# A change to a kernel

A Trainium2 kernel in raw Bass. Each change is traced through the code before it is run; then its result is given, and at the end why.

## The inputs

From the reference program:

~~~python
kernel_name = 'mk_prb_d1_jaxref_r8_49c55d'
_drawn_inputs = setup_inputs
def setup_inputs(seed: int=0):
    np.random.seed(seed)
    _w = jnp.asarray
    def _L0_attn_setup():
        import jax, jax.numpy as jnp
        import numpy as np
        D_MODEL = 256
        HEADS = 16
        HEAD_DIM = D_MODEL // HEADS
        key = jax.random.key(seed)
        k1, k2, k3 = jax.random.split(key, 3)
        B, S = (1, 256)
        x = jax.random.normal(k1, (B, S, D_MODEL), dtype=jnp.float32)
        Wqkv_w = jax.random.normal(k2, (D_MODEL + 2 * HEAD_DIM, D_MODEL), dtype=jnp.float32) * D_MODEL ** (-0.5)
        Wqkv_b = jnp.zeros((D_MODEL + 2 * HEAD_DIM,), dtype=jnp.float32)
        out_w = jax.random.normal(k3, (D_MODEL, D_MODEL), dtype=jnp.float32) * D_MODEL ** (-0.5)
        out_b = jnp.zeros((D_MODEL,), dtype=jnp.float32)
        return {'x': x, 'Wqkv_w': Wqkv_w, 'Wqkv_b': Wqkv_b, 'out_w': out_w, 'out_b': out_b}
    _L0_attn_in = _L0_attn_setup()
    def _L0_ffn_setup():
        import jax, jax.numpy as jnp
        import numpy as np
        D_MODEL = 256
        FFN_HIDDEN = 256
        N_EXPERTS = 16
        TOP_K = 4
        key = jax.random.key(seed)
        k1, k2, k3, k4, k5 = jax.random.split(key, 5)
        scale = 1.0 / np.sqrt(D_MODEL)
        x = jax.random.normal(k1, (2, 512, D_MODEL), dtype=jnp.float32)
        w_router = jax.random.normal(k2, (N_EXPERTS, D_MODEL), dtype=jnp.float32) * scale
        w_gate = jax.random.normal(k3, (N_EXPERTS, D_MODEL, FFN_HIDDEN), dtype=jnp.float32) * scale
        w_up = jax.random.normal(k4, (N_EXPERTS, D_MODEL, FFN_HIDDEN), dtype=jnp.float32) * scale
        w_down = jax.random.normal(k5, (N_EXPERTS, FFN_HIDDEN, D_MODEL), dtype=jnp.float32) * (1.0 / np.sqrt(FFN_HIDDEN))
        return {'x': x, 'w_router': w_router, 'w_gate': w_gate, 'w_up': w_up, 'w_down': w_down}
    _L0_ffn_in = _L0_ffn_setup()
    _d = {'L0_attn_x': _L0_attn_in['x'], 'L0_attn_Wqkv_w': _L0_attn_in['Wqkv_w'], 'L0_attn_Wqkv_b': _L0_attn_in['Wqkv_b'], 'L0_attn_out_w': _L0_attn_in['out_w'], 'L0_attn_out_b': _L0_attn_in['out_b'], 'L0_ffn_w_router': _L0_ffn_in['w_router'], 'L0_ffn_w_gate': _L0_ffn_in['w_gate'], 'L0_ffn_w_up': _L0_ffn_in['w_up'], 'L0_ffn_w_down': _L0_ffn_in['w_down']}
    _x0 = _d['L0_attn_x']
    _d['L0_attn_x'] = jax.random.normal(jax.random.fold_in(jax.random.key(seed), 1), (8, 256, 256), dtype=_x0.dtype)
    del _x0
    return _d
def setup_inputs(seed=0):
    import zlib
    import numpy as np
    out = dict(_drawn_inputs(seed))
    spreads = {'L0_attn_Wqkv_b': (0.0, 0.1), 'L0_attn_out_b': (0.0, 0.1)}
    factors = {}
    for name, (base, spread) in spreads.items():
        noise = np.random.default_rng([zlib.crc32(name.encode()), seed]).standard_normal(out[name].shape)
        drawn = base * np.exp(spread * noise) if base else spread * noise
        out[name] = jnp.asarray(drawn.astype(out[name].dtype))
    for name, factor in factors.items():
        out[name] = (out[name] * factor).astype(out[name].dtype)
    return out
~~~

## The kernel

This version passes the check below. Parts that the changes do not touch are left out, as marked.

~~~python
from contextlib import ExitStack
import concourse.bass as bass
from concourse import mybir
ALU = mybir.AluOpType
ACT = mybir.ActivationFunctionType
AX = mybir.AxisListType
F32 = mybir.dt.float32
F32R = mybir.dt.float32r
BF16 = mybir.dt.bfloat16
I32 = mybir.dt.int32
U32 = mybir.dt.uint32
P = 128
TOP_K = 4
LN_EPS = 1e-5
MASKED = -1e30
class Steps:
    def __init__(self, eng, sem):
        self.eng, self.sem, self.n = eng, sem, 0
    def __call__(self, ins):
        self.n += 1
        ins.then_inc(self.sem, 1)
        self.eng.wait_ge(self.sem, self.n)
def attention_and_experts(nc, x, wqkv, bqkv, wout, bout, wrouter, wgate, wup, wdown, out):
    B, S, D = x.shape
    E, _, F = wgate.shape
    T = B * S
    NT = T // P
    HD = (wqkv.shape[0] - D) // 2
    H = D // HD
    KC = D // P
    FC = F // P
    GT = 4
    NG = NT // GT
    GW = GT * P
    NQ = H // 4
    RING = 4
    MT = -(-((T * TOP_K + E * (P - 1)) // P) // RING) * RING
    NOROW = T * TOP_K
    assert (D, S, F, HD, E, KC, FC) == (2 * P, 2 * P, 2 * P, 16, 16, 2, 2) and T & (T - 1) == 0
    VW = 32
    QSCALE = float(HD) ** -0.5
    x_rows = x.rearrange("b s d -> (b s) d")
    out_rows = out.rearrange("b s d -> (b s) d")
    xn_d = nc.dram_tensor("xn_d", (T, D), F32).ap()
    q_d = nc.dram_tensor("q_d", (2, D, T), F32).ap()
    k_d = nc.dram_tensor("k_d", (2, HD, T), F32).ap()
    slots_d = nc.dram_tensor("slots_d", (P * MT, 1), I32).ap()
    y_d = nc.dram_tensor("y_d", (TOP_K * T, D), F32).ap()
    with ExitStack() as ctx:
        def sb(name, shape, dt=F32):
            return ctx.enter_context(nc.sbuf_tensor(name, shape, dt))
        def sem(name):
            return ctx.enter_context(nc.semaphore(name))
        bank = ctx.enter_context(nc.psum_tensor("bank", [P, 8, 512], F32))
        wgu = sb("wgu", [P, E * KC, 2 * F])
        wdn = sb("wdn", [P, E * FC, D])
# ... lines 57 to 96 left out
        PADT = NT // 2
        scan_t = sb("scan_t", [P, 2, PADT + NT, E])
        PADE = E // 2
# ... lines 100 to 110 left out
        tile_e = sb("tile_e", [1, MT], I32)
# ... lines 112 to 117 left out
        WORK = 32 * 256
        with nc.sbuf_tensor("early", [P, WORK], F32) as early:
            pass
        with nc.sbuf_tensor("qs", [P, 2, H, S], F32R) as qs:
            pass
        late = sb("late", [P, WORK])
        def carve(region, spans, at=0):
            found = []
            for n in spans:
                found.append(region[:, at:at + n])
                at += n
            assert at <= WORK
            return found
# ... lines 131 to 153 left out
        experts_in = sem("experts_in")
# ... lines 155 to 191 left out
        rows_ready = sem("rows_ready")
# ... lines 193 to 215 left out
        gathered = [sem(f"gathered{r}") for r in range(RING)]
        y_sent = [sem(f"y_sent{r}") for r in range(RING)]
        xgT_ps = sem("xgT_ps")
        xgT_ready = sem("xgT_ready")
        gu_ps = sem("gu_ps")
        silu_ready = sem("silu_ready")
        h_ready = sem("h_ready")
        hT_ps = sem("hT_ps")
        hT_ready = sem("hT_ready")
        dn_ps = sem("dn_ps")
        y_ready = sem("y_ready")
# ... lines 227 to 230 left out
        N_W = 10
        N_EXP = 12
        block = ctx.enter_context(nc.Block())
        @block.sync
        def _(sp):
# ... lines 236 to 262 left out
            sp.wait_ge(list_init, 1)
            sp.dma_start(slots_d.rearrange("(p j) a -> p (j a)", p=P), put_row[:, 0:MT]).then_inc(init_stored, 16)
            sp.wait_ge(k_stored, 32 * NG)
            for r in range(4):
# ... lines 267 to 271 left out
            def load_q(b, buf, half):
                hs = slice(half * H // 2, (half + 1) * H // 2)
                for r in range(4):
                    src = q_d[r % 2].rearrange("(h d) t -> d h t", d=HD)[:, hs, bass.ds(b * S, S)]
                    sp.dma_start(qs[16 * r:16 * r + 16, buf, hs, :].bitcast(F32), src).then_inc(q_in[buf][half], 16)
            def load_m(b, buf):
                sp.wait_ge(mtl_ready, b + 1)
                for a in range(2):
                    sp.dma_start(qs[64 + a:65 + a, buf, :, :].bitcast(F32), mt[:, buf, a, :].bitcast(F32)).then_inc(m_in[buf], 16)
            def load_next(b, buf):
                sp.wait_ge(s_ps, 12 * (b - 2) + 6)
                load_q(b, buf, 0)
                sp.wait_ge(s_ps, 12 * (b - 2) + 12)
                load_q(b, buf, 1)
# ... lines 286 to 295 left out
            for b in range(2):
                sp.wait_ge(scattered[b], 16 * TOP_K * NT // 2)
            sp.dma_start(put_row[:, 0:MT], slots_d.rearrange("(p j) a -> p (j a)", p=P)).then_inc(list_in, 16)
            for r in range(RING):
                sp.wait_ge(y_sent[r], 16 * (MT // RING))
            def load_y(t, buf):
                sp.dma_start(yc[:, buf], y_d.rearrange("(k t) d -> t k d", k=TOP_K)[bass.ds(t * P, P)]
                             ).then_inc(y_in[buf], 16)
            def store_out(t, buf):
                sp.wait_ge(added, t + 1)
                sp.dma_start(out_rows[bass.ds(t * P, P), :], oc[:, buf]).then_inc(out_sent[buf], 16)
            load_y(0, 0)
            load_y(1, 1)
# ... lines 309 to 317 left out
        def _(pool):
# ... lines 319 to 328 left out
            const(pool.memset(below[:], 1.0))
            const(pool.affine_select(out=mask_q[:], in_=mask_q[:], compare_op=ALU.is_ge, fill=MASKED, base=0,
                               pattern=[[0, 2], [-1, P]], channel_multiplier=1))
            const(pool.affine_select(out=mask_k[:], in_=mask_k[:], compare_op=ALU.is_ge, fill=MASKED, base=0,
                               pattern=[[0, 4], [1, P]], channel_multiplier=-1))
            const(pool.affine_select(out=below[:], in_=below[:], compare_op=ALU.is_ge, fill=0.0, base=-1,
                               pattern=[[1, P]], channel_multiplier=-1))
            const(pool.memset(ones_b[:], 1.0))
# ... lines 337 to 342 left out
            const(pool.memset(scan_e[:], 0.0))
            const(pool.iota(iota_e[:], [[1, E]], base=0, channel_multiplier=0,
                      allow_small_or_imprecise_dtypes=True))
            const(pool.iota(row_of[:], [[P, NT], [T, TOP_K]], base=0, channel_multiplier=1))
            const(pool.iota(tile_no[:], [[1, MT]], base=0, channel_multiplier=0,
                      allow_small_or_imprecise_dtypes=True))
            pool.iota(put_row[:], [[0, MT + RING]], base=NOROW, channel_multiplier=0).then_inc(list_init, 1)
            pool.wait_ge(w_in, 16 * N_W)
            for t in range(NT):
                pool.wait_ge(xn_ready, t + 1)
                pool.tensor_tensor(xs[:, t, :], xs[:, t, :], bo[:, :], ALU.add).then_inc(xb_ready, 1)
            def copy_kv(b, buf):
                if not isinstance(b, int) or b:
                    pool.wait_ge(kv_ready, b * 2)
                pool.wait_ge(k_all_in, 64)
                pool.tensor_copy(ks[0:64, buf, :], k_all[0:64, bass.ds(b * S, S)]).then_inc(kv_ready, 1)
                pool.wait_ge(kv_ready, b * 2 + 1)
                pool.tensor_copy(vs[:, buf], v_all[:, bass.ds(b * 2, 2), :]).then_inc(kv_ready, 1)
            pool.wait_ge(vrT_ps, NG)
            pool.wait_ge(q_stored, 32 * NG)
# ... lines 363 to 373 left out
            pool.wait_ge(route_ready, 1)
            last_slot = pool.to_reg(P * MT - 1)
            def copied(sem, value):
                pool.wait_ge(sem, value)
                pool.sem_inc(pool_gate, 1)
            def scatter_slots(t, buf, used):
                if used is not None:
                    pool.wait_ge(route_ready, 1)
                    pool.wait_ge(scattered[buf], used)
                pool.tensor_copy(scat_to[:, buf, :], slot_i[:, bass.ds(t, 1), :]).then_inc(scat_copied, 1)
                pool.tensor_copy(scat_val[:, buf, :], row_of[:, bass.ds(t, 1), :]).then_inc(scat_copied, 1)
                for k in range(TOP_K):
                    if k == 0:
                        copied(scat_copied, t * 2 + 2)
                    pool.indirect_dma_start(
                        slots_d, bass.IndirectOffsetOnAxis(ap=scat_to[:, buf, k:k + 1], axis=0),
                        scat_val[:, buf, k:k + 1], None, bounds_check=last_slot, oob_is_err=False,
                    ).then_inc(scattered[buf], 16)
            for u in range(2):
                scatter_slots(u, u, None)
            with pool.Fori(1, B) as b:
                for u in range(2):
                    scatter_slots(b * 2 + u, u, b * (16 * TOP_K))
            with pool.Fori(1, B // 2) as i:
                for u in range(2):
                    b = i * 2 + u
                    pool.wait_ge(k_all_in, 64)
                    pool.wait_ge(pv_ps, (b - 1) * NQ)
                    copy_kv(b, u)
            pool.wait_ge(kv_ready, 2 * B)
            pool.wait_ge(rows_ready, 1)
            last_row = pool.to_reg(T - 1)
            last_out = pool.to_reg(T * TOP_K - 1)
            pool.wait_ge(s_ps, 12 * B)
            def gather(j, r, wait):
                if wait:
                    pool.wait_ge(rows_ready, 1)
                    pool.wait_ge(xgT_ps, j - RING + 1)
                pool.tensor_copy(get_now[:, r:r + 1], get_row[:, bass.ds(j, 1)]).then_inc(now_ready, 1)
                copied(now_ready, j + 1)
                pool.indirect_dma_start(
                    xg[:, r, :], None, xn_d, bass.IndirectOffsetOnAxis(ap=get_now[:, r:r + 1], axis=0),
                    bounds_check=last_row, oob_is_err=False).then_inc(gathered[r], 16)
            def send(j, r):
                pool.wait_ge(rows_ready, 1)
                pool.wait_ge(y_ready, j + 1)
                pool.tensor_copy(put_now[:, r:r + 1], put_row[:, bass.ds(j, 1)]).then_inc(put_ready, 1)
                copied(put_ready, j + 1)
                pool.indirect_dma_start(
                    y_d, bass.IndirectOffsetOnAxis(ap=put_now[:, r:r + 1], axis=0), ys[:, r, :], None,
                    bounds_check=last_out, oob_is_err=False).then_inc(y_sent[r], 16)
            AHEAD = RING - 1
            for j in range(AHEAD):
                gather(j, j, False)
            for u in range(RING):
                gather(u + AHEAD, (u + AHEAD) % RING, u + AHEAD >= RING)
                send(u, u)
            with pool.Fori(1, MT // RING) as i:
                for u in range(RING):
                    gather(i * RING + u + AHEAD, (u + AHEAD) % RING, True)
                    send(i * RING + u, u)
            for r in range(RING):
                pool.wait_ge(gathered[r], 16 * (MT // RING + (r < AHEAD)))
        @block.tensor
        def _(pe):
            pe.wait_ge(masks, 4)
            pe.wait_ge(w_in, 16 * N_W)
            for c in range(KC):
                for m in range(KC):
                    last = pe.transpose(bank[:, 6, c * D + m * P:c * D + (m + 1) * P],
                                        wq_nat[:, m, c * P:(c + 1) * P], ident[:, :])
            last.then_inc(w_ps, 1)
            for c in range(KC):
                last = pe.transpose(bank[:, 5, c * 48:(c + 1) * 48], wvrk_nat[0:48, c * P:(c + 1) * P],
                                    ident[0:48, 0:48])
            last.then_inc(w_ps, 1)
# ... lines 450 to 454 left out
            def transpose_x(g):
                if g:
                    pe.wait_ge(xT_act, g)
                    pe.wait_ge(xT_dve, g)
                for u in range(GT):
                    pe.wait_ge(xn_ready, GT * g + u + 1)
                    for c in range(KC):
                        t = pe.transpose(bank[:, c, u * P:(u + 1) * P], xn[:, g % 2, u, c * P:(c + 1) * P],
                                         ident[:, :])
                        if u == GT - 1:
                            t.then_inc(xT_ps, 1)
# ... lines 466 to 499 left out
            flat = chosen[:].rearrange("p t e -> p (t e)")
            pe.matmul(bank[:, 6, 0:NT * E], below[:, :], flat, start=True, stop=True).then_inc(place_ps, 1)
            pe.matmul(bank[:, 7, 0:NT * E], ones_b[:, :], flat, start=True, stop=True).then_inc(place_ps, 1)
            def scores_for_max(b, buf, n):
                pair, qt = n // 2, n % 2
                if n == 0:
                    pe.wait_ge(q_in[buf][0], 64 * (b // 2 + 1) if isinstance(b, int) else (b - buf) * 32 + 64)
                if n == 8:
                    pe.wait_ge(q_in[buf][1], 64 * (b // 2 + 1) if isinstance(b, int) else (b - buf) * 32 + 64)
                if not (isinstance(b, int) and b == 0 and n < 2):
                    pe.wait_ge(max_done, b * 16 + (n - 1))
                A = bank[:, n % 2, :]
                for k in range(2):
                    pe.matmul(A[:, k * S:(k + 1) * S], qs[:, buf, 2 * pair + k, qt * P:(qt + 1) * P],
                              k_all[:, bass.ds(b * S, S)], start=(k == 0), stop=True, skip_group_check=True)
                diag = A.rearrange("p (k t) -> p k t", k=2)[:, :, qt * P:(qt + 1) * P]
                pe.matmul(diag, ident_b[:, :], mask_q[:], start=False, stop=True,
                          skip_group_check=True).then_inc(p1_ps, 1)
            def transpose_max(b, buf):
                pe.wait_ge(max_done, b * 16 + 16)
                for qt in range(2):
                    t = pe.transpose(bank[0:H, 7, qt * P:(qt + 1) * P], nmax[:, buf, qt, :], ident[:, :])
                t.then_inc(mt_ps, 1)
            def scores(b, buf, q, r):
# ... lines 524 to 526 left out
                A = bank[:, 2 + n % 2, :]
# ... lines 528 to 551 left out
            def context(b, buf, qt):
                if qt == 0:
                    pe.wait_ge(ct_ready, b * NQ + NQ)
                if not (isinstance(b, int) and b == 0 and qt == 0):
                    pe.wait_ge(ctx_ready, b * 2 + qt)
                for q in range(NQ):
                    t = pe.transpose(bank[:, 6, q * P:(q + 1) * P], ct[:, buf, q, qt * P:(qt + 1) * P],
                                     ident[:, :])
                t.then_inc(c_ps, 1)
            def transpose_context(b, qt):
                pe.wait_ge(ctx_ready, b * 2 + (qt + 1))
                for c in range(KC):
                    t = pe.transpose(bank[:, 7, c * P:(c + 1) * P], ctx_n[:, c * P:(c + 1) * P], ident[:, :])
                t.then_inc(t_ps, 1)
            def project_out(b, qt):
                pe.wait_ge(cxt_ready, b * 2 + (qt + 1))
                for c in range(KC):
                    mm = pe.matmul(bank[:, 7, 0:D], cxt[:, c, :], woT[:, c, :], start=(c == 0),
                                   stop=(c == KC - 1))
                mm.then_inc(o_ps, 1)
            def batch(b, buf, first=False, ahead=True):
                pe.wait_ge(m_in[buf], 32 * (b // 2 + 1) if isinstance(b, int) else (b - buf) * 16 + 32)
                pe.wait_ge(kv_ready, b * 2 + 2)
                other = 1 - buf
                n = 0
                for q in range(NQ):
                    if not first:
                        if q == 1:
                            context(b - 1, other, 0)
                        if q == 2:
                            project_out(b - 1, 0)
                    scores(b, buf, q, 0)
                    scores(b, buf, q, 1)
                    if ahead:
                        for _ in range([3, 3, 4, 0][q]):
                            scores_for_max(b + 1, other, n)
                            n += 1
                    if not first and q == 2:
                        context(b - 1, other, 1)
                    if q:
                        weigh_v(b, buf, q - 1)
                    elif not first:
                        weigh_v(b - 1, other, NQ - 1)
                    if not first and q == 3:
                        if ahead:
                            pe.wait_ge(mtl_ready, b + 2)
                        else:
                            pe.wait_ge(o_added, b * 2 - 1)
                        transpose_context(b - 1, 1)
                    scores(b, buf, q, 2)
                    if ahead:
                        for _ in range([3, 3, 0, 0][q]):
                            scores_for_max(b + 1, other, n)
                            n += 1
                    if not first and q == 1:
                        pe.wait_ge(mtl_ready, b + 1)
                        if not (isinstance(b, int) and b == 1):
                            pe.wait_ge(o_added, b * 2 - 2)
                        transpose_context(b - 1, 0)
                    if q == 2 and ahead:
                        if first:
                            pe.wait_ge(mtl_ready, 1)
                        else:
                            pe.wait_ge(o_added, b * 2 - 1)
                        transpose_max(b + 1, other)
                    if not first and q == 3:
                        project_out(b - 1, 1)
            pe.wait_ge(masks, 16)
# ... lines 620 to 624 left out
            transpose_max(0, 0)
            batch(0, 0, first=True)
            batch(1, 1)
            with pe.Fori(1, B // 2 - 1) as i:
                batch(i * 2, 0)
                batch(i * 2 + 1, 1)
            batch(B - 2, 0)
            batch(B - 1, 1, ahead=False)
            weigh_v(B - 1, 1, NQ - 1)
            context(B - 1, 1, 0)
            pe.wait_ge(o_added, 2 * B - 2)
            transpose_context(B - 1, 0)
            project_out(B - 1, 0)
            context(B - 1, 1, 1)
            pe.wait_ge(o_added, 2 * B - 1)
            transpose_context(B - 1, 1)
            project_out(B - 1, 1)
            pe.wait_ge(experts_in, 16 * N_EXP)
            pe.wait_ge(tile_e_ready, 1)
            pe.wait_ge(exp_done, 12 * B)
            pe.wait_ge(ct_ready, NQ * B)
            def tile_xT(j, r, last_read):
                pe.wait_ge(gathered[r], last_read)
                if not (isinstance(j, int) and j == 0):
                    pe.wait_ge(xgT_ready, j)
                for c in range(KC):
                    t = pe.transpose(bank[:, 0, c * P:(c + 1) * P], xg[:, r, c * P:(c + 1) * P], ident[:, :])
                t.then_inc(xgT_ps, 1)
            def tile_gate_up(j, buf):
                e = pe.value_load(tile_e[0:1, bass.ds(j, 1)], min_val=0, max_val=E - 1)
                pe.wait_ge(xgT_ready, j + 1)
                if not (isinstance(j, int) and j < 2):
                    pe.wait_ge(h_ready, j - 1)
                for c in range(KC):
                    mm = pe.matmul(bank[:, 1 + buf, :], xT[:, buf, c, :],
                                   wgu[:, bass.ds(e * KC + c, 1), :], start=(c == 0), stop=(c == KC - 1))
                mm.then_inc(gu_ps, 1)
            def tile_hT(j, buf):
                pe.wait_ge(h_ready, j + 1)
                if not (isinstance(j, int) and j == 0):
                    pe.wait_ge(hT_ready, j)
                for c in range(FC):
                    t = pe.transpose(bank[:, 3, c * P:(c + 1) * P], hh[:, buf, c * P:(c + 1) * P], ident[:, :])
                t.then_inc(hT_ps, 1)
            def tile_down(j, buf):
                e = pe.value_load(tile_e[0:1, bass.ds(j, 1)], min_val=0, max_val=E - 1)
                pe.wait_ge(hT_ready, j + 1)
                if not (isinstance(j, int) and j < 2):
                    pe.wait_ge(y_ready, j - 1)
                for c in range(FC):
                    mm = pe.matmul(bank[:, 4 + buf, 0:D], hT[:, buf, c, :],
                                   wdn[:, bass.ds(e * FC + c, 1), :], start=(c == 0), stop=(c == FC - 1))
                mm.then_inc(dn_ps, 1)
            def tiles(base, turn, first):
                for u in range(RING):
                    j = base + u
                    tile_gate_up(j, u % 2)
                    tile_xT(j + 1, (u + 1) % RING, turn * 16 + (32 if u == RING - 1 else 16))
                    if not (first and u == 0):
                        tile_down(j - 1, (u + 1) % 2)
                    tile_hT(j, u % 2)
            tile_xT(0, 0, 16)
            tiles(0, 0, True)
            with pe.Fori(1, MT // RING) as i:
                tiles(i * RING, i, False)
            tile_down(MT - 1, 1)
        @block.scalar
        def _(act):
            for c4 in range(4):
                es = slice(c4 * E // 4, (c4 + 1) * E // 4)
                gs = slice(es.start * KC, es.stop * KC)
                act.dma_start(wgu[:, gs, 0:F], wgate[es].rearrange("e (c p) f -> p (e c) f", p=P)
                              ).then_inc(experts_in, 16)
                act.dma_start(wgu[:, gs, F:2 * F], wup[es].rearrange("e (c p) f -> p (e c) f", p=P)
                              ).then_inc(experts_in, 16)
                act.dma_start(wdn[:, gs, :], wdown[es].rearrange("e (c p) f -> p (e c) f", p=P)
                              ).then_inc(experts_in, 16)
            act.wait_ge(w_in, 16 * N_W)
            act.wait_ge(w_ps, 2)
            act.activation(wqT[:].rearrange("p c e -> p (c e)"), bank[:, 6, :], ACT.Copy,
                           scale=QSCALE).then_inc(w_act, 1)
            act.activation(wvrkT[:].rearrange("p c e -> p (c e)"), bank[:, 5, 0:KC * 48],
                           ACT.Copy).then_inc(w_act, 1)
            act.wait_ge(var_ready, 1)
            act.activation(std0[:, :], var_e[:, :], ACT.Sqrt).then_inc(std_ready, 1)
            for g in range(NG):
                act.wait_ge(xT_ps, 2 * g + 1)
                if g >= 2:
                    act.wait_ge(proj_ps, 3 * (g - 1))
                act.activation(xnT[:, g % 2, 0, :], bank[:, 0, :], ACT.Copy).then_inc(xT_act, 1)
                act.wait_ge(proj_ps, 3 * g + 1)
                if g:
# ... lines 717 to 723 left out
                if g:
                    act.wait_ge(q_stored, 32 * g)
                else:
                    act.wait_ge(w_ps, 3)
                    act.wait_ge(w_dve, 2)
# ... lines 729 to 734 left out
            def exp_scores(b, n):
                act.wait_ge(s_ps, b * 12 + (n + 1))
                if not (isinstance(b, int) and b == 0 and n < 6):
                    act.wait_ge(pv_ps, b * NQ + (n // 3 - 1))
                act.activation(pt[:, n % 6, :], bank[:, 2 + n % 2, :], ACT.Exp).then_inc(exp_done, 1)
            def keep_context(b, buf, q):
                act.wait_ge(pv_ps, b * NQ + (q + 1))
                if not (isinstance(b, int) and b < 2):
                    act.wait_ge(c_ps, b * 2 - 2)
                act.activation(ct[:, buf, q, :], bank[:, 4 + q % 2, 0:S], ACT.Copy).then_inc(ct_ready, 1)
            def keep_cxt(b, qt):
                act.wait_ge(t_ps, b * 2 + (qt + 1))
                if not (isinstance(b, int) and b == 0 and qt == 0):
                    act.wait_ge(o_ps, b * 2 + qt)
                act.activation(cxt[:].rearrange("p c t -> p (c t)"), bank[:, 7, 0:D], ACT.Copy
                               ).then_inc(cxt_ready, 1)
            def keep_max(b, buf):
                act.wait_ge(mt_ps, b + 1)
                act.activation(mt[:, buf, 0, :], bank[0:H, 7, 0:S], ACT.Copy).then_inc(mth_ready, 1)
            def batch(b, buf, first=False, ahead=True):
                other = 1 - buf
                for q in range(NQ):
                    if q == 2 and not first:
                        keep_cxt(b - 1, 0)
                    exp_scores(b, 3 * q)
                    exp_scores(b, 3 * q + 1)
                    if q:
                        keep_context(b, buf, q - 1)
                    elif not first:
                        keep_context(b - 1, other, NQ - 1)
                    if q == 3 and not first:
                        keep_cxt(b - 1, 1)
                    exp_scores(b, 3 * q + 2)
                    if q == 2 and ahead:
                        keep_max(b + 1, other)
            keep_max(0, 0)
            act.wait_ge(tile_e_ready, 1)
            batch(0, 0, first=True)
            batch(1, 1)
            with act.Fori(1, B // 2 - 1) as i:
                batch(i * 2, 0)
                batch(i * 2 + 1, 1)
            batch(B - 2, 0)
            batch(B - 1, 1, ahead=False)
            keep_context(B - 1, 1, NQ - 1)
            keep_cxt(B - 1, 0)
            keep_cxt(B - 1, 1)
            def tile_silu(j, buf):
                act.wait_ge(gu_ps, j + 1)
                if not (isinstance(j, int) and j < 2):
                    act.wait_ge(h_ready, j - 1)
                act.activation(sg[:, buf, :], bank[:, 1 + buf, 0:F], ACT.Silu).then_inc(silu_ready, 1)
            def tile_xT(j, buf):
                act.wait_ge(xgT_ps, j + 1)
                if not (isinstance(j, int) and j < 2):
                    act.wait_ge(gu_ps, j - 1)
                act.activation(xT[:, buf].rearrange("p c t -> p (c t)"), bank[:, 0, 0:D], ACT.Copy
                               ).then_inc(xgT_ready, 1)
            def tile_y(j, r, sent):
                act.wait_ge(dn_ps, j + 1)
                if sent is not None:
                    act.wait_ge(y_sent[r], sent)
                act.activation(ys[:, r, :], bank[:, 4 + r % 2, 0:D], ACT.Copy).then_inc(y_ready, 1)
            def tiles(base, turn, first):
                for u in range(RING):
                    j = base + u
                    tile_silu(j, u % 2)
                    tile_xT(j + 1, (u + 1) % 2)
                    if first:
                        if u:
                            tile_y(j - 1, u - 1, None)
                    elif u == 0:
                        if isinstance(turn, int) and turn == 1:
                            tile_y(j - 1, RING - 1, None)
                        else:
                            tile_y(j - 1, RING - 1, turn * 16 - 16)
                    else:
                        tile_y(j - 1, u - 1, turn * 16)
            tile_xT(0, 0)
            tiles(0, 0, True)
            tiles(RING, 1, False)
            with act.Fori(2, MT // RING) as i:
                tiles(i * RING, i, False)
            tile_y(MT - 1, RING - 1, 16 * (MT // RING - 1))
        @block.vector
        def _(dve):
            ln = Steps(dve, dve_ln)
            for t in range(NT):
                dve.wait_ge(x_in[t // GT], 16)
                last = dve.bn_stats(stats[:, t, :], xs[:, t, :])
            ln(last)
            for t in range(NT):
                last = dve.bn_aggr(mv[:, t, :], stats[:, t, :])
            ln(last)
            dve.tensor_scalar(var_e[:, :], mv[:, :, 1], LN_EPS, None, ALU.add).then_inc(var_ready, 1)
            dve.wait_ge(std_ready, 1)
            ln(dve.reciprocal(rstd[:, :], std0[:, :]))
            ln(dve.tensor_tensor(rstd[:, :], rstd[:, :], var_e[:, :], ALU.mult))
            ln(dve.tensor_tensor(rstd[:, :], rstd[:, :], std0[:, :], ALU.add))
            ln(dve.tensor_scalar(rstd[:, :], rstd[:, :], 0.5, None, ALU.mult))
            ln(dve.reciprocal(rstd[:, :], rstd[:, :]))
            def normalise(g):
                if g >= 2:
                    dve.wait_ge(xT_ps, 2 * (g - 1))
                    dve.wait_ge(xn_stored[g % 2], 16 * (g // 2))
                for u in range(GT):
                    t = g * GT + u
                    dve.tensor_scalar(xn[:, g % 2, u, :], xs[:, t, :], mv[:, t, 0:1], rstd[:, t:t + 1],
                                      ALU.subtract, ALU.mult).then_inc(xn_ready, 1)
            normalise(0)
            dve.wait_ge(w_ps, 3)
            dve.tensor_copy(woT[:].rearrange("p c e -> p (c e)"), bank[:, 7, :]).then_inc(w_dve, 1)
            dve.tensor_scalar(bq_s[:, :], bq[:, :], QSCALE, None, ALU.mult).then_inc(w_dve, 1)
            dve.wait_ge(w_dve, 2)
            dve.wait_ge(masks, 15)
# ... lines 850 to 871 left out
            def over_e(ap):
                return ap.unsqueeze(2).to_broadcast([P, NT, E])
            rt(dve.tensor_reduce(rowstat[:, :], logits[:], AX.X, ALU.max))
            dve.tensor_tensor(logits[:], logits[:], over_e(rowstat[:, :]), ALU.subtract).then_inc(shifted, 1)
# ... lines 876 to 926 left out
            rt(dve.tensor_copy(slot_i[:], slot_f[:]))
            rt(dve.tensor_scalar(slot_p[:], slot_i[:], P - 1, None, ALU.bitwise_and))
            rt(dve.tensor_scalar(slot_i[:], slot_i[:], P.bit_length() - 1, None, ALU.logical_shift_right))
            rt(dve.tensor_copy(slot_pf[:], slot_p[:]))
            rt(dve.tensor_copy(slot_f[:], slot_i[:]))
            rt(dve.scalar_tensor_tensor(out=slot_f[:], in0=slot_pf[:], scalar=float(MT), in1=slot_f[:],
                                        op0=ALU.mult, op1=ALU.add))
            dve.tensor_copy(slot_i[:], slot_f[:]).then_inc(route_ready, 1)
            rt(dve.tensor_tensor(tile_ge, tile_no[:].unsqueeze(2).to_broadcast([1, MT, E]),
                                 end[0:1].unsqueeze(1).to_broadcast([1, MT, E]), ALU.is_ge))
            rt(dve.tensor_reduce(tile_ef[:], tile_ge, AX.X, ALU.add))
            dve.tensor_scalar(tile_e[:], tile_ef[:], float(E - 1), None, ALU.min).then_inc(tile_e_ready, 1)
            def row_max(b, buf, n):
                pair, qt = n // 2, n % 2
                dve.wait_ge(p1_ps, b * 16 + (n + 1))
                A = bank[:, n % 2, :].rearrange("p (k t) -> p k t", k=2)
                dve.tensor_reduce(nmax[:, buf, qt, 2 * pair:2 * pair + 2], A[:, :, 0:(qt + 1) * P], AX.X, ALU.max,
                                  negate=True).then_inc(max_done, 1)
            def split_max(b, buf):
                dve.wait_ge(mth_ready, b + 1)
                dve.tensor_tensor(mt[:, buf, 1, :], bank[0:H, 7, 0:S], mt[:, buf, 0, :].bitcast(F32),
                                  ALU.subtract).then_inc(mtl_ready, 1)
            def normalise_context(b, qt):
                dve.wait_ge(c_ps, b * 2 + (qt + 1))
                c = bank[:, 6, :].rearrange("p (h v) -> p h v", h=H)
                dve.reciprocal(rden[:, qt, :], c[:, :, HD]).then_inc(rden_ready, 1)
                dve.wait_ge(rden_ready, b * 2 + (qt + 1))
                if not (isinstance(b, int) and b == 0 and qt == 0):
                    dve.wait_ge(t_ps, b * 2 + qt)
                dve.tensor_tensor(ctx_n[:].rearrange("p (h v) -> p h v", h=H), c[:, :, 0:HD],
                                  rden[:, qt, :].unsqueeze(2).to_broadcast([P, H, HD]), ALU.mult
                                  ).then_inc(ctx_ready, 1)
            def add_out(b, qt):
                dve.wait_ge(o_ps, b * 2 + (qt + 1))
                tile = xs[:, bass.ds(b * 2 + qt, 1), :].rearrange("p a d -> p (a d)")
                dve.tensor_tensor(tile, tile, bank[:, 7, 0:D], ALU.add).then_inc(o_added, 1)
            def batch(b, buf, first=False, ahead=True):
                other = 1 - buf
                def maxima(a, z):
                    if ahead:
                        for n in range(a, z):
                            row_max(b + 1, other, n)
                maxima(0, 6)
                if not first:
                    normalise_context(b - 1, 0)
                maxima(6, 12)
                if not first:
                    add_out(b - 1, 0)
                maxima(12, 16)
                if not first:
                    normalise_context(b - 1, 1)
                if ahead:
                    split_max(b + 1, other)
                if not first:
                    add_out(b - 1, 1)
            for n in range(16):
                row_max(0, 0, n)
            split_max(0, 0)
            dve.wait_ge(xb_ready, NT)
            batch(0, 0, first=True)
            batch(1, 1)
            with dve.Fori(1, B // 2 - 1) as i:
                batch(i * 2, 0)
                batch(i * 2 + 1, 1)
            batch(B - 2, 0)
            batch(B - 1, 1, ahead=False)
            for qt in range(2):
                normalise_context(B - 1, qt)
                add_out(B - 1, qt)
            dve.wait_ge(list_in, 16)
            dve.tensor_scalar(get_row[:, :], put_row[:, :], T - 1, None, ALU.bitwise_and).then_inc(rows_ready, 1)
            def tile_h(j, buf):
                dve.wait_ge(silu_ready, j + 1)
                if not (isinstance(j, int) and j < 2):
                    dve.wait_ge(hT_ps, j - 1)
                dve.tensor_tensor(hh[:, buf, :], sg[:, buf, :], bank[:, 1 + buf, F:2 * F], ALU.mult
                                  ).then_inc(h_ready, 1)
            def tile_hT(j, buf):
                dve.wait_ge(hT_ps, j + 1)
                if not (isinstance(j, int) and j < 2):
                    dve.wait_ge(dn_ps, j - 1)
                dve.tensor_copy(hT[:, buf].rearrange("p c t -> p (c t)"), bank[:, 3, 0:F]).then_inc(hT_ready, 1)
            def tiles(base):
                for u in range(RING):
                    tile_h(base + u, u % 2)
                    tile_hT(base + u, u % 2)
            tiles(0)
            with dve.Fori(1, MT // RING) as i:
                tiles(i * RING)
            def combine(t, buf, came, gone):
                dve.wait_ge(y_in[buf], came)
                if gone is not None:
                    dve.wait_ge(out_sent[buf], gone)
                for k in range(TOP_K):
                    prev = xs[:, bass.ds(t, 1), :].rearrange("p a d -> p (a d)") if k == 0 else oc[:, buf]
                    if k:
                        dve.wait_ge(combined, t * (TOP_K - 1) + k)
                    step = dve.scalar_tensor_tensor(
                        out=oc[:, buf], in0=yc[:, buf, k, :],
                        scalar=coef[:, bass.ds(t, 1), k:k + 1].rearrange("p a b -> p (a b)"),
                        in1=prev, op0=ALU.mult, op1=ALU.add)
                    step.then_inc(added if k == TOP_K - 1 else combined, 1)
            for u in range(2):
                combine(u, u, 16, None)
            with dve.Fori(1, NT // 2) as i:
                for u in range(2):
                    combine(i * 2 + u, u, i * 16 + 16, i * 16)
_INS = ['L0_attn_x', 'L0_attn_Wqkv_w', 'L0_attn_Wqkv_b', 'L0_attn_out_w', 'L0_attn_out_b',
        'L0_ffn_w_router', 'L0_ffn_w_gate', 'L0_ffn_w_up', 'L0_ffn_w_down']
_OUTS = [((8, 256, 256), 'float32')]
def kernel(**inputs):
# ... lines 1038 to 1040 left out
    from concourse.bass_utils import run_bass_kernel_spmd as _run
    nc = _bacc.Bacc("TRN2", target_bir_lowering=False, num_devices=1)
    arrays, args = {}, []
    for name in _INS:
        a = _np.ascontiguousarray(inputs[name])
        arrays[f"in_{name}_dram"] = a
        args.append(nc.dram_tensor(f"in_{name}_dram", a.shape, _mybir.dt.from_np(a.dtype), kind="ExternalInput").ap())
    for i, (shape, dtype) in enumerate(_OUTS):
        dt = _mybir.dt.from_np(_np.dtype(dtype))
        args.append(nc.dram_tensor(f"out_{i}_dram", shape, dt, kind="ExternalOutput").ap())
    attention_and_experts(nc, *args)
    r = _run(nc, [arrays], core_ids=[0])
    return r.results[0]["out_0_dram"]
~~~

## The check

Each version is built for the chip and then run in the instruction-level simulator with its race detector on. The run must end, and the outputs must be finite and agree with the reference within bounds. A version can fail by a data race, a semaphore race, a deadlock, NaN or inf, wrong values, a read of memory that it has not written, or a refusal by the build. The simulator fills memory that was never written with NaN and refuses most reads of bytes that still belong to an earlier tile.

## Change 1, to the kernel above

~~~diff
--- before.py
+++ after.py
@@ -407,7 +407,6 @@
             pool.wait_ge(s_ps, 12 * B)
             def gather(j, r, wait):
                 if wait:
-                    pool.wait_ge(rows_ready, 1)
                     pool.wait_ge(xgT_ps, j - RING + 1)
                 pool.tensor_copy(get_now[:, r:r + 1], get_row[:, bass.ds(j, 1)]).then_inc(now_ready, 1)
                 copied(now_ready, j + 1)
@@ -415,7 +414,6 @@
                     xg[:, r, :], None, xn_d, bass.IndirectOffsetOnAxis(ap=get_now[:, r:r + 1], axis=0),
                     bounds_check=last_row, oob_is_err=False).then_inc(gathered[r], 16)
             def send(j, r):
-                pool.wait_ge(rows_ready, 1)
                 pool.wait_ge(y_ready, j + 1)
                 pool.tensor_copy(put_now[:, r:r + 1], put_row[:, bass.ds(j, 1)]).then_inc(put_ready, 1)
                 copied(put_ready, j + 1)
@@ -423,15 +421,18 @@
                     y_d, bass.IndirectOffsetOnAxis(ap=put_now[:, r:r + 1], axis=0), ys[:, r, :], None,
                     bounds_check=last_out, oob_is_err=False).then_inc(y_sent[r], 16)
             AHEAD = RING - 1
+            def tiles(base, first):
+                for u in range(RING):
+                    gather(base + u + AHEAD, (u + AHEAD) % RING, not (first and u == 0))
+                    if not (first and u < 2):
+                        send(base + u - 2, (u - 2) % RING)
             for j in range(AHEAD):
                 gather(j, j, False)
-            for u in range(RING):
-                gather(u + AHEAD, (u + AHEAD) % RING, u + AHEAD >= RING)
-                send(u, u)
+            tiles(0, True)
             with pool.Fori(1, MT // RING) as i:
-                for u in range(RING):
-                    gather(i * RING + u + AHEAD, (u + AHEAD) % RING, True)
-                    send(i * RING + u, u)
+                tiles(i * RING, False)
+            for u in range(2):
+                send(MT - 2 + u, RING - 2 + u)
             for r in range(RING):
                 pool.wait_ge(gathered[r], 16 * (MT // RING + (r < AHEAD)))
         @block.tensor
@@ -643,62 +644,52 @@
             pe.wait_ge(tile_e_ready, 1)
             pe.wait_ge(exp_done, 12 * B)
             pe.wait_ge(ct_ready, NQ * B)
-            def tile_xT(j, r, last_read):
-                pe.wait_ge(gathered[r], last_read)
-                if not (isinstance(j, int) and j == 0):
-                    pe.wait_ge(xgT_ready, j)
+            def tile_xT(j, r, came):
+                pe.wait_ge(gathered[r], came)
                 for c in range(KC):
                     t = pe.transpose(bank[:, 0, c * P:(c + 1) * P], xg[:, r, c * P:(c + 1) * P], ident[:, :])
                 t.then_inc(xgT_ps, 1)
-            def tile_gate_up(j, buf):
-                e = pe.value_load(tile_e[0:1, bass.ds(j, 1)], min_val=0, max_val=E - 1)
+            def expert(j):
+                return pe.value_load(tile_e[0:1, bass.ds(j, 1)], min_val=0, max_val=E - 1)
+            def tile_gate_up(j, buf, e):
                 pe.wait_ge(xgT_ready, j + 1)
-                if not (isinstance(j, int) and j < 2):
-                    pe.wait_ge(h_ready, j - 1)
                 for c in range(KC):
                     mm = pe.matmul(bank[:, 1 + buf, :], xT[:, buf, c, :],
                                    wgu[:, bass.ds(e * KC + c, 1), :], start=(c == 0), stop=(c == KC - 1))
                 mm.then_inc(gu_ps, 1)
             def tile_hT(j, buf):
                 pe.wait_ge(h_ready, j + 1)
-                if not (isinstance(j, int) and j == 0):
-                    pe.wait_ge(hT_ready, j)
                 for c in range(FC):
                     t = pe.transpose(bank[:, 3, c * P:(c + 1) * P], hh[:, buf, c * P:(c + 1) * P], ident[:, :])
                 t.then_inc(hT_ps, 1)
-            def tile_down(j, buf):
-                e = pe.value_load(tile_e[0:1, bass.ds(j, 1)], min_val=0, max_val=E - 1)
+            def tile_down(j, buf, e):
                 pe.wait_ge(hT_ready, j + 1)
-                if not (isinstance(j, int) and j < 2):
-                    pe.wait_ge(y_ready, j - 1)
                 for c in range(FC):
                     mm = pe.matmul(bank[:, 4 + buf, 0:D], hT[:, buf, c, :],
                                    wdn[:, bass.ds(e * FC + c, 1), :], start=(c == 0), stop=(c == FC - 1))
                 mm.then_inc(dn_ps, 1)
             def tiles(base, turn, first):
+                es = {}
                 for u in range(RING):
                     j = base + u
-                    tile_gate_up(j, u % 2)
+                    es[u] = expert(j)
+                    tile_gate_up(j, u % 2, es[u])
+                    if not (first and u < 2) and u < 2:
+                        es[u - 2] = expert(j - 2)
                     tile_xT(j + 1, (u + 1) % RING, turn * 16 + (32 if u == RING - 1 else 16))
+                    if not (first and u < 2):
+                        tile_down(j - 2, u % 2, es[u - 2])
                     if not (first and u == 0):
-                        tile_down(j - 1, (u + 1) % 2)
-                    tile_hT(j, u % 2)
+                        tile_hT(j - 1, (u + 1) % 2)
             tile_xT(0, 0, 16)
             tiles(0, 0, True)
             with pe.Fori(1, MT // RING) as i:
                 tiles(i * RING, i, False)
-            tile_down(MT - 1, 1)
+            tile_down(MT - 2, 0, expert(MT - 2))
+            tile_hT(MT - 1, 1)
+            tile_down(MT - 1, 1, expert(MT - 1))
         @block.scalar
         def _(act):
-            for c4 in range(4):
-                es = slice(c4 * E // 4, (c4 + 1) * E // 4)
-                gs = slice(es.start * KC, es.stop * KC)
-                act.dma_start(wgu[:, gs, 0:F], wgate[es].rearrange("e (c p) f -> p (e c) f", p=P)
-                              ).then_inc(experts_in, 16)
-                act.dma_start(wgu[:, gs, F:2 * F], wup[es].rearrange("e (c p) f -> p (e c) f", p=P)
-                              ).then_inc(experts_in, 16)
-                act.dma_start(wdn[:, gs, :], wdown[es].rearrange("e (c p) f -> p (e c) f", p=P)
-                              ).then_inc(experts_in, 16)
             act.wait_ge(w_in, 16 * N_W)
             act.wait_ge(w_ps, 2)
             act.activation(wqT[:].rearrange("p c e -> p (c e)"), bank[:, 6, :], ACT.Copy,
@@ -767,6 +758,15 @@
                     exp_scores(b, 3 * q + 2)
                     if q == 2 and ahead:
                         keep_max(b + 1, other)
+            for c4 in range(4):
+                es = slice(c4 * E // 4, (c4 + 1) * E // 4)
+                gs = slice(es.start * KC, es.stop * KC)
+                act.dma_start(wgu[:, gs, 0:F], wgate[es].rearrange("e (c p) f -> p (e c) f", p=P)
+                              ).then_inc(experts_in, 16)
+                act.dma_start(wgu[:, gs, F:2 * F], wup[es].rearrange("e (c p) f -> p (e c) f", p=P)
+                              ).then_inc(experts_in, 16)
+                act.dma_start(wdn[:, gs, :], wdown[es].rearrange("e (c p) f -> p (e c) f", p=P)
+                              ).then_inc(experts_in, 16)
             keep_max(0, 0)
             act.wait_ge(tile_e_ready, 1)
             batch(0, 0, first=True)
@@ -781,13 +781,9 @@
             keep_cxt(B - 1, 1)
             def tile_silu(j, buf):
                 act.wait_ge(gu_ps, j + 1)
-                if not (isinstance(j, int) and j < 2):
-                    act.wait_ge(h_ready, j - 1)
                 act.activation(sg[:, buf, :], bank[:, 1 + buf, 0:F], ACT.Silu).then_inc(silu_ready, 1)
             def tile_xT(j, buf):
                 act.wait_ge(xgT_ps, j + 1)
-                if not (isinstance(j, int) and j < 2):
-                    act.wait_ge(gu_ps, j - 1)
                 act.activation(xT[:, buf].rearrange("p c t -> p (c t)"), bank[:, 0, 0:D], ACT.Copy
                                ).then_inc(xgT_ready, 1)
             def tile_y(j, r, sent):
@@ -800,22 +796,17 @@
                     j = base + u
                     tile_silu(j, u % 2)
                     tile_xT(j + 1, (u + 1) % 2)
-                    if first:
-                        if u:
-                            tile_y(j - 1, u - 1, None)
-                    elif u == 0:
-                        if isinstance(turn, int) and turn == 1:
-                            tile_y(j - 1, RING - 1, None)
-                        else:
-                            tile_y(j - 1, RING - 1, turn * 16 - 16)
-                    else:
-                        tile_y(j - 1, u - 1, turn * 16)
+                    if u < 2 and not first:
+                        tile_y(j - 2, u + 2, None if isinstance(turn, int) and turn == 1 else turn * 16 - 16)
+                    elif u >= 2:
+                        tile_y(j - 2, u - 2, None if first else turn * 16)
             tile_xT(0, 0)
             tiles(0, 0, True)
             tiles(RING, 1, False)
             with act.Fori(2, MT // RING) as i:
                 tiles(i * RING, i, False)
-            tile_y(MT - 1, RING - 1, 16 * (MT // RING - 1))
+            for u in range(2):
+                tile_y(MT - 2 + u, RING - 2 + u, 16 * (MT // RING - 1))
         @block.vector
         def _(dve):
             ln = Steps(dve, dve_ln)
@@ -997,22 +988,20 @@
             dve.tensor_scalar(get_row[:, :], put_row[:, :], T - 1, None, ALU.bitwise_and).then_inc(rows_ready, 1)
             def tile_h(j, buf):
                 dve.wait_ge(silu_ready, j + 1)
-                if not (isinstance(j, int) and j < 2):
-                    dve.wait_ge(hT_ps, j - 1)
                 dve.tensor_tensor(hh[:, buf, :], sg[:, buf, :], bank[:, 1 + buf, F:2 * F], ALU.mult
                                   ).then_inc(h_ready, 1)
             def tile_hT(j, buf):
                 dve.wait_ge(hT_ps, j + 1)
-                if not (isinstance(j, int) and j < 2):
-                    dve.wait_ge(dn_ps, j - 1)
                 dve.tensor_copy(hT[:, buf].rearrange("p c t -> p (c t)"), bank[:, 3, 0:F]).then_inc(hT_ready, 1)
-            def tiles(base):
+            def tiles(base, first):
                 for u in range(RING):
                     tile_h(base + u, u % 2)
-                    tile_hT(base + u, u % 2)
-            tiles(0)
+                    if not (first and u == 0):
+                        tile_hT(base + u - 1, (u + 1) % 2)
+            tiles(0, True)
             with dve.Fori(1, MT // RING) as i:
-                tiles(i * RING)
+                tiles(i * RING, False)
+            tile_hT(MT - 1, 1)
             def combine(t, buf, came, gone):
                 dve.wait_ge(y_in[buf], came)
                 if gone is not None:
~~~

### Trace

1. Hunks in order.
- Pool `gather`/`send`: the repeated `rows_ready` waits go.
- Pool loop: `send` now trails by two tiles, with two sends after the loop (`y_ready`, `y_sent`, `put_now`).
- PE: waits on `xgT_ready` (old), `h_ready` (j-1), `hT_ready` (old) and `y_ready` go. `tile_down` trails by two and `tile_hT` by one, with a new tail. Banks 0, 1-2, 3, 4-5.
- ACT: the twelve expert loads move below the projections (`wgu`, `wdn`, `experts_in`).
- ACT tile code: waits on `h_ready` and `gu_ps` go, and `tile_y` trails by two (`ys`, banks 4-5).
- DVE: waits on `hT_ps` (j-1) and `dn_ps` go, and `tile_hT` trails by one (`hh`, `hT`).

2. Sizes: T = 2048 and E = 16, so (8192 + 2032) // 128 = 79, rounded up to RING gives MT = 80. Loops run 20 turns of 4.

3. Pool reads of `get_row` and `put_row` without the wait. `pool.wait_ge(rows_ready, 1)` still stands before `last_row`, on the same queue. DVE raises it after `dve.wait_ge(list_in, 16)`, so the DMA into `put_row` is covered too. Closed by that line.

4. Pool rings. Iteration J issues gather(J+3), which waits for `xgT_ps` >= J, so the transpose of tile J-1, the last user of that `xg` slot, is complete. J = 0 uses fresh slot 3. send(J-2) rewrites `put_now[r]`; its earlier DMA, tile J-6, is complete because `y_ready` J-1 follows ACT's wait on that slot's `y_sent`. Pool sends tiles 0..77 in the loop and 78, 79 after it, slots 2 and 3. The counts agree.

5. Moved loads. All printed `wgu` and `wdn` readers on PE follow `pe.wait_ge(experts_in, 16 * N_EXP)`, 192, and twelve loads of 16 still give 192. Both are separate `sb` tensors. Lines 57 to 96 are left out, so nothing is claimed of other uses.

6. Bank 0: may tile_xT(j+1) overwrite while ACT still reads tile j? In PE iteration j, `pe.wait_ge(xgT_ready, j + 1)` in `tile_gate_up` precedes it. That value means ACT has copied tile j. Closed for j = 0, 40 and 79.

7. Banks 1 and 2: gate_up(j) needs tile_h(j-2) complete. PE iteration j-1 ends with tile_hT(j-2), which waits for `h_ready` >= j-1. For j = 2 that is h_ready 1, from iteration 1. DVE's h(j-2) itself followed silu(j-2), so both readers are done.

8. Bank 3: tile_hT(j-1) needs DVE's copy of tile j-2, `hT_ready` >= j-1. tile_down(j-2) just before it waits for exactly that. At j = 1 there is no earlier tile. In the tail, down(78) waits for hT_ready 79, then hT(79) writes. Ordered.

9. SBUF buffers.
- `sg`: silu(j) waits for gu_ps j+1, and gate_up(j) follows PE's wait for h_ready j-1.
- `xT`: ACT's tile_xT(j+1) needs gate_up(j-1); silu(j) just before it waited for gu_ps j+1.
- `hh`: h(j) needs PE's transpose j-2; DVE's own tile_hT(j-2) in iteration j-1 waited for hT_ps j-1.
- `hT`: the copy of tile j-1 needs down(j-3); its hT_ps >= j comes from a transpose issued after down(j-2), and the Trainium skill's tensor engine page says matmuls complete in program order.

All four hold, the last copy (79) included, since down(77) precedes it on PE.

10. Banks 4 and 5: down(k) overwrites what tile_y(k-2) reads, and `pe.wait_ge(y_ready, j - 1)` is gone. Which other wait stands in? In the loop, down(J-2) runs in PE iteration J after xgT_ready >= J+1. ACT makes that value with tile_xT(J) in its iteration J-1. tile_y(J-4) sits in ACT iteration J-2, earlier on that queue, which the PSUM page describes as strict FIFO. Example J = 4: down(2) follows xgT_ready 5, from ACT iteration 3; tile_y(0) is in iteration 2. J = 79: down(77) follows xgT_ready 80, from ACT iteration 78; tile_y(75) is in iteration 77. The loop is covered.

11. Tail, down(78), bank 4, against tile_y(76). ACT iteration 78 runs silu(78), xT(79), y(76); iteration 79 runs silu(79), xT(80), y(77). down(78) waits for hT_ready 79. DVE's tile_hT(78) comes after tile_h(79) in DVE iteration 79, and that waits for silu_ready 80. silu(79) is behind y(76) on ACT. Covered, by a longer chain.

12. Tail, down(79), bank 5, against tile_y(77), slot 1, bank 4 + 1 % 2 = 5. down(79) waits for `hT_ready` 80. Backwards: DVE hT(79) waits for hT_ps 80; PE hT(79) waits for h_ready 80; DVE h(79) waits for silu_ready 80; that is silu(79). On ACT, xT(80) and tile_y(77) come after silu(79), so this chain does not contain them. PE has no wait for xgT_ready 81: the wait in iteration 79 is for 80, from ACT iteration 78.

13. Another route to PE might be `gathered`. PE's last gather wait is for tile 80, issued in Pool iteration 77; the latest send ahead of it is send(74), hence y_ready 75, tile 74. It does not reach tile 77. tile_y(77) also waits for `y_sent[1]` >= 304, the DMA of tile 73, so its start can be late. Nothing bounds it before PE's write. The finding: PE's write of bank 5 for tile 79 and ACT's read of bank 5 for tile 77 are unordered. The PSUM page of the Trainium skill lists such a same-bank pairing as a collision the hardware does not arbitrate.

14. Remaining places. `ys` slots: turn i, u < 2 writes slots 2, 3 after i-1 sends, `turn * 16 - 16`; u >= 2 writes slots 0, 1 after i sends, `turn * 16`; tail 304. Correct. Experts: `es[-2]` and `es[-1]` are loaded for u = 0, 1 with j-2; `es[0]`, `es[1]` serve u = 2, 3. Correct values.

15. Deadlock: PE iteration J needs h(J-1) and hT copy J-2, both fed by silu(J-1) and transposes already issued. ACT y(J-2) needs down(J-2) in PE iteration J and the send of J-6 in Pool iteration J-4. No cycle.

16. Weighing: values would normally be right, since ACT probably finishes tile 77 while PE and DVE pass tiles 78 and 79. The missing order in step 12 is nevertheless in the program on every run, and a detector that works from waits should report it. A detector that needs actual overlap in time is the main route to a pass. The forecast is a data race on bank 5 in the tail.

Verdict before the run: it fails with a data race (chance of passing: 15 in 100).

### Result

The version failed with a data race.

~~~text
PsumBankConflict: PSUM bank conflict (core 0): PE WRITE(bank) and the earlier Activation READ(bank) both use PSUM bank 5, partitions 0-31, and nothing orders them: the earlier instruction is Activation instruction #427 and engine PE is only synchronized with Activation instructions through #425.
Prior Instruction I-3186 : ACT Activation wait:S[y_sent1]>=R[Activation_tmp_3154] out=[dt.float32@late_set+3328:[[8192, 128], [1, 256]]] in=[dt.float32@bank_set+2560:[[4096, 128], [1, 256]], 0, 1, 0] func=ActivationFunctionType.Copy  update:S[y_ready]++1
Current Instruction I-2569 :  PE Matmult out=[dt.float32@bank_set+2560:[[4096, 128], [1, 256]]] in=[dt.float32@wdn_set:R[PE_tmp_2567][[8192, 128], [1, 256]], dt.float32@late_set+2816:[[8192, 128], [1, 128]]] start_tensor_calc=True stop_tensor_calc=False tile_size=(128, 128) tile_position=(0, 0) 
~~~

## Trying a fix

Step 12 found it. The prior instruction is tile_y(77), #427, waiting on y_sent1; the current one is down(79)'s first Matmult, into bank 5. PE's #425 is silu(79). A repair must give PE y_ready 78 there; step 11 already covers down(78).

~~~diff
--- before.py
+++ after.py
@@ -688,4 +688,5 @@
             tile_down(MT - 2, 0, expert(MT - 2))
             tile_hT(MT - 1, 1)
+            pe.wait_ge(y_ready, MT - 2)
             tile_down(MT - 1, 1, expert(MT - 1))
         @block.scalar
~~~

The value MT - 2 is 78, which ACT reaches when tile_y(77) completes, so the bank 5 read precedes the write. tile_y(77) needs only down(77) and the send of tile 73, both issued without down(79), so no cycle forms. The increments for tiles 78 and 79 follow the counted ones on ACT. The remaining risk is a later fault hidden by this stop, in the last sends; the traced counts there agree. Chance of passing: 92 in 100.

The patched version passed the check.

The run confirms that the one added wait orders the pair and ends, in the simulator; the patched version was not run on a chip. It cures the fault: `tile_down(79)` now waits for `tile_y(77)`, and so also for `tile_xT(80)` ahead of it on ACT, and the rest of the change stays. "needs only down(77) and the send of tile 73" omits silu(79) and `tile_xT(80)`, ahead on ACT, whose matmuls and transposes on PE precede the wait. "must give" is too strong: issuing `tile_y(77)` before silu(79) would also order it.

## Why change 1 failed

The deciding rule is that accesses by different engines to one bank × quadrant must be ordered. The PSUM page of the Trainium skill says that the chip raises `PSUM_COLLISION` and returns wrong data instead of stalling, so a chip run could end in that error whenever the two overlap (not run). Before the change, `pe.wait_ge(y_ready, j - 1)` in `tile_down` protected these lines directly.

The trace in hindsight. The forecast was right, by the true cause. Step 12 decided it, and step 13 closed the other route: the gather for tile 80 carries only y_ready 75.

Recounted: MT = 80, `experts_in` 192, `y_sent[1]` 304.

Step 5 set aside uses of `wgu` and `wdn` in left-out lines, and step 16's remark on timing was a guess. The result settles that the checker works from ordering and reports the pair. The patched version's pass supports steps 10 and 11 in the simulator only: the patch adds no wait in the loop or ahead of `tile_down(78)`, which still rests on the chain through silu(79).

To carry over. When waits that guard a reused bank or buffer are dropped because other waits imply them, redo the implication for each access that they guarded, those after the loop included, where the wait that carried it (here the one on `xgT_ready`) may no longer be issued.
